# Embedding look-up, pairwise bilinear field interactions and a three-layer MLP

A Trainium2 kernel in raw Bass, and a series of changes to it. Each change is traced through the code, then its result is given.

The batch runs in four chunks of 512 rows, and the 40 fields form ten groups of four. Groups of hot fields are looked up by matmuls of one-hot `hot` slots against a table split into three bf16 parts, summed in `mlp_ps` and drained to `eT`; the other groups, and two of the four hot ones in the last chunk, are gathered by the Pool queue into `rows` and transposed into `eT` by the Vector engine. Each chunk has 50 quads: the TensorEngine's `transform` fills `tps`, the Vector engine multiplies it by `eT` into `prods`, and `reduce` sums the products into `zps`, which the Scalar engine drains to `zs` once per k-tile of at most eight quads. The MLP of the chunk before shares `mlp_ps` with the look-ups in an order fixed by `plan_sides`. Each engine has its own instruction stream, and counting semaphores such as `multiplied`, `reduced`, `hot_used` and `t_filled` order the engines.

## The inputs

The reference program's inputs, by name, type and shape:

~~~text
dense_ctx: float32 [2048, 16]
ids: int32 [2048, 40]
tbl_0: float32 [1000, 32]
tbl_1: float32 [1250, 32]
tbl_2: float32 [1000, 32]
tbl_3: float32 [12500, 32]
tbl_4: float32 [1000, 32]
tbl_5: float32 [125000, 32]
tbl_6: float32 [12500, 32]
tbl_7: float32 [1000, 32]
tbl_8: float32 [1000, 32]
tbl_9: float32 [12500, 32]
tbl_10: float32 [12500, 32]
tbl_11: float32 [1000, 32]
tbl_12: float32 [125000, 32]
tbl_13: float32 [1000, 32]
tbl_14: float32 [125000, 32]
tbl_15: float32 [1250, 32]
tbl_16: float32 [125000, 32]
tbl_17: float32 [1250, 32]
tbl_18: float32 [1000, 32]
tbl_19: float32 [1250, 32]
tbl_20: float32 [1000, 32]
tbl_21: float32 [125000, 32]
tbl_22: float32 [125000, 32]
tbl_23: float32 [1000, 32]
tbl_24: float32 [12500, 32]
tbl_25: float32 [125000, 32]
tbl_26: float32 [1000, 32]
tbl_27: float32 [12500, 32]
tbl_28: float32 [1250, 32]
tbl_29: float32 [12500, 32]
tbl_30: float32 [1250, 32]
tbl_31: float32 [1000, 32]
tbl_32: float32 [1000, 32]
tbl_33: float32 [1000, 32]
tbl_34: float32 [1000, 32]
tbl_35: float32 [1250, 32]
tbl_36: float32 [1000, 32]
tbl_37: float32 [1250, 32]
tbl_38: float32 [1000, 32]
tbl_39: float32 [1250, 32]
W_top1: float32 [796, 512]
b_top1: float32 [512]
W_top2: float32 [512, 256]
b_top2: float32 [256]
W_top3: float32 [256, 1]
L0_rec_W: float32 [780, 32, 32]
~~~

## The kernel

This version passes the check below.

~~~python
import math
from contextlib import ExitStack
import numpy as np
import concourse.bass as bass
from concourse import mybir
F32 = mybir.dt.float32
BF16 = mybir.dt.bfloat16
I32 = mybir.dt.int32
I16 = mybir.dt.int16
ACT = mybir.ActivationFunctionType
ALU = mybir.AluOpType
PART = 128
BATCH, FIELDS, EMB, DENSE = 2048, 40, 32, 16
HID1, HID2 = 512, 256
CHUNK = 512
CHUNKS = BATCH // CHUNK
Q = PART // EMB
GROUPS = FIELDS // Q
GATHERS = CHUNK // EMB
PAIRS = FIELDS * (FIELDS - 1) // 2
PER_KT = EMB // Q
DENSE_ROW = Q * (PER_KT - 1)
M1, M2 = HID1 // PART, HID2 // PART
MIXES = ((0, 1, 1, 1), (0, 0, 0, 1), (1, 1, 0, 0))
def plan_quads():
    quads = []
    for p in range(GROUPS // 2):
        c, g = 2 * p, 2 * p + 1
        mix = [("mix", p, k) for k in range(len(MIXES))]
        both = [[(0, g, ("group", c)), (1, g, mix[2]), (2, c, mix[1]), (3, c, mix[1])],
                [(0, c, ("group", g)), (1, c, mix[0]), (3, g, ("group", g)), (2, g, mix[2])]]
        of_c = [[(r, c, ("group", other)) for r in range(Q)] for other in range(c)]
        of_g = [[(r, g, ("group", other)) for r in range(Q)] for other in range(c)]
        quads += of_c + of_g[:2] + both + of_g[2:]
    return quads
def fields_of(tile):
    if tile[0] == "group":
        return [tile[1] * Q + q for q in range(Q)]
    return [(2 * tile[1] + side) * Q + q for q, side in enumerate(MIXES[tile[2]])]
def groups_in(tile):
    return {field // Q for field in fields_of(tile)}
QUAD = plan_quads()
QUADS = len(QUAD)
TOTAL = CHUNKS * QUADS
KT = -(-QUADS // PER_KT)
assert QUADS % PER_KT < PER_KT and {frozenset((g * Q + r, f)) for quad in QUAD for r, g, tile in quad for f in fields_of(tile)
                                    if f != g * Q + r} == {frozenset((a, b)) for b in range(FIELDS) for a in range(b)}
def groups_of(n):
    return {g for g in range(GROUPS) for _, moving, tile in QUAD[n] if g == moving or g in groups_in(tile)}
def mixed_of(n):
    return next((tile[1] for _, _, tile in QUAD[n] if tile[0] == "mix"), None)
def first_quad(g):
    return next(n for n in range(QUADS) if g in groups_of(n))
def last_quad(g):
    return [n for n in range(QUADS) if g in groups_of(n)][-1]
MIXED = [[n for n in range(QUADS) if mixed_of(n) == p] for p in range(GROUPS // 2)]
ROW_SLOTS, ET_SLOTS, PROD_SLOTS, IDS_SLOTS = 4, 14, 3, 3
PAIR_BANKS = 3
TRANSPOSE_AHEAD = 1
LOADS = [(0, 3), (3, 10), (10, 21), (21, 36), (36, QUADS)]
LAYERS = [(KT, M1), (M1, M2), (M2, 1)]
MLP_OUTS = M1 + M2 + 1
MLP_STEPS = [(layer_, m_, k_) for layer_, (ins_, outs_) in enumerate(LAYERS)
             for m_ in range(outs_) for k_ in range(ins_)]
def mlp_out(layer, m):
    return sum(outs for _, outs in LAYERS[:layer]) + m
HOT_ROWS = 1000
HOT_FIELDS = [0, 2, 4, 7, 8, 11, 13, 18, 20, 23, 26, 31, 32, 33, 34, 36]
PERM = HOT_FIELDS + [f for f in range(FIELDS) if f not in HOT_FIELDS]
HOT_GROUPS = len(HOT_FIELDS) // Q
HOT_COUNT = (4, 4, 4, 2)
HOTS = [(t, g) for t in range(CHUNKS) for g in range(HOT_COUNT[t])]
GATHERED = [(t, g) for t in range(CHUNKS) for g in range(HOT_COUNT[t], GROUPS)]
UNITS, PARTS_OF = 8, 3
HOT_SLOTS = 4
SPLITS = [(g, part) for g in range(HOT_GROUPS) for part in range(PARTS_OF - 1)]
def batches(t, steps):
    tiles = {}
    for step in steps:
        tiles.setdefault(step[1:4], []).append(step)
    made = []
    for at, tile in enumerate(tiles.values()):
        if t == CHUNKS - 1:
            starts = list(range(0, len(tile) - (at == 0), 2))
        else:
            starts = list(range(0, len(tile) - 1, 2)) if t > 1 else [0, 4] if at < 2 else [0]
        made += [tile[a:b] for a, b in zip(starts, starts[1:] + [len(tile)])]
    return made
CYCLES = [(0,)] + [(at, at + 1) for at in range(1, TOTAL - 1, 2)] + [(TOTAL - 1,)]
def plan_sides():
    sides = {at: [] for at in range(TOTAL)}
    for h, at in ((2, 0), (3, 2)):
        for u in range(UNITS):
            sides[at + u // HOT_SLOTS].append(("hot", h, u))
    own = HOT_COUNT[0]
    units = [("hot", h, u) for h in range(own, own + HOT_COUNT[1]) for u in range(UNITS)]
    for k, unit in enumerate(units):
        sides[UNITS_FROM + k // 3 * 4 + k % 3].append(unit)
    for t in range(1, CHUNKS):
        steps = batches(t, [("mlp", t - 1) + step for step in MLP_STEPS])
        hots = [h for h, (t_, _) in enumerate(HOTS) if t_ == t + 1]
        twos = range(t * QUADS + 1, (t + 1) * QUADS, 2)
        blocks = []
        for batch in steps:
            blocks.append(batch)
            if batch[-1][2] == 0 and batch[-1][3] < len(hots) and batch[-1][4] == KT - 1:
                blocks += [(hots[batch[-1][3]], u) for u in range(0, UNITS, 2)]
        assert len(blocks) <= len(twos)
        for at, block in zip(twos, blocks):
            if isinstance(block, tuple):
                h, u = block
                sides[at].append(("hot", h, u))
                sides[at + 1].append(("hot", h, u + 1))
            else:
                sides[at] += block
    for k, n in enumerate(EARLY_AT):
        sides[(CHUNKS - 1) * QUADS + n].append(("mlp", CHUNKS - 1, 0, 0, k))
    return sides
UNITS_FROM = 7
EARLY_AT = (41, 41, 43, 45, 47)
SIDES = plan_sides()
def plan_look_ups():
    parts = {at: [] for at in range(TOTAL)}
    spread = 0
    for at, items in SIDES.items():
        for kind, *step in items:
            if kind == "hot":
                for part in range(PARTS_OF):
                    if HOTS[step[0]][0] == 1:
                        parts[UNITS_FROM + spread // 9 * 4 + max(0, spread % 9 - 1) // 2].append((*step, part))
                        spread += 1
                    else:
                        parts[at].append((*step, part))
    return parts
LOOK_UPS = plan_look_ups()
EARLY = [("mlp", CHUNKS - 1, 0, 0, k) for k in range(len(EARLY_AT))]
def by_scalar(h, u):
    t, g = HOTS[h]
    return [g > 1 and u == 5, ((h - HOT_COUNT[0]) * UNITS + u) % 3 > 0, u % 2 == 1][min(t, 2)]
def made_until(h, u, scalar):
    return sum(by_scalar(h_, u_) == scalar for h_ in range(len(HOTS)) for u_ in range(UNITS) if (h_, u_) <= (h, u))
MADE_AHEAD = 4
MAKES = {at: [] for at in range(TOTAL)}
MAKES[0] = [(2, u) for u in range(HOT_SLOTS, UNITS)]
for unit in range(UNITS):
    MAKES[3 if by_scalar(3, unit) else 1 + unit // HOT_SLOTS].append((3, unit))
for side_at, items in SIDES.items():
    for item in items:
        if item[0] == "hot" and HOTS[item[1]][0] > 1:
            MAKES[side_at - MADE_AHEAD].append(item[1:])
        elif item[0] == "hot" and HOTS[item[1]][0] == 1:
            MAKES[side_at - (2 if by_scalar(*item[1:]) else 4)].append(item[1:])
def steps_of(at):
    return [item for item in SIDES[at] if item[0] == "mlp"]
def use_of(item):
    return ("hot", item[1]) if item[0] == "hot" else ("mlp", item[1], mlp_out(item[2], item[3]))
USES = list(dict.fromkeys([("hot", 0), ("hot", 1)] + [use_of(item) for at in SIDES for item in SIDES[at]]))
USE_BEFORE = dict(zip(USES[1:], USES))
LAST_MADE = {unit[0]: at for at, made in MAKES.items() for unit in made}
IDS_AT = {}
for later in range(IDS_SLOTS + 2, len(HOTS)):
    IDS_AT.setdefault(LAST_MADE[later - IDS_SLOTS] + 2, []).append(later)
MIXED_AT = {t * QUADS + first_quad(2 * p + 1) - (2 if p == 0 else 0): (t, p) for t in range(CHUNKS) for p in range(GROUPS // 2)
            if (t, p) != (0, 0)}
FIRST_MIXES = [(0, 0, 0, 1), (0, 1, 0, 3), (0, 2, 2, 4), (1, 0, 1, 2), (1, 0, 2, 4), (1, 1, 3, 4), (1, 2, 0, 2)]
assert all({q for side_, k_, a, b in FIRST_MIXES if (side_, k_) == (side, k) for q in range(a, b)} ==
           {q for q in range(Q) if MIXES[k][q] == side} for side in range(2) for k in range(len(MIXES)))
PARTS_AT = [0, 6, 11]
TWO_WORK, STEP_WORK, UNIT_WORK, PRODUCT_WORK = 4.25, 0.86, 0.62, 1.15
FIRST_AHEAD, LAST_AHEAD = 23, 6
def plan_work():
    now, halves, begins = 0, [], []
    for cycle in CYCLES:
        items = [item[0] for at in cycle for item in SIDES[at]]
        end = now + TWO_WORK * len(cycle) / 2 + STEP_WORK * items.count("mlp") + UNIT_WORK * items.count("hot")
        end = max(end, now + 2 * len(cycle) * PRODUCT_WORK)
        begins += [now, end - 3 * PRODUCT_WORK][:len(cycle)]
        halves += [now + 1.5 * PRODUCT_WORK, now + 2.5 * PRODUCT_WORK, end - PRODUCT_WORK, end][:2 * len(cycle)]
        now = end
    return halves, begins
def plan_gathers():
    _, begins = plan_work()
    needed = [begins[t * QUADS + first_quad(g) - TRANSPOSE_AHEAD] - LAST_AHEAD for t, g in GATHERED]
    due, now = [], -FIRST_AHEAD
    while len(due) < GATHERS * len(GATHERED):
        pace, k = min(((needed[k] - now) / (GATHERS * (k + 1) - len(due)), k) for k in range(len(due) // GATHERS, len(GATHERED)))
        due += [now + pace * i for i in range(GATHERS * (k + 1) - len(due))]
        now = needed[k]
    return due
HALVES_DONE, GATHERS_DUE = plan_work()[0], plan_gathers()
def halves_due(k, m):
    return sum(done <= GATHERS_DUE[k * GATHERS + m] for done in HALVES_DONE)
def units_due(k, m):
    return math.floor(2 * UNITS * (1 + GATHERS_DUE[k * GATHERS + m] / (FIRST_AHEAD - 5)))
def wait(engine, semaphore, count):
    if count > 0:
        engine.wait_ge(semaphore, count)
def hots_until(t, g):
    return HOTS.index((t, g)) + 1
def gathered_until(t, g):
    return sum(h <= (t, g) for h in GATHERED)
def build(nc, ids, bases, table, hot_ids, hot_table, dense, wt, w1, b1, w2, b2, w3, out):
    ctx = ExitStack()
    with ctx:
        def sb(name, shape, dt=F32):
            return ctx.enter_context(nc.sbuf_tensor(name, shape, dt))
        def sem(name):
            return ctx.enter_context(nc.semaphore(name))
        weights = sb("weights", [PART, QUADS, PART])
        rows = sb("rows", [PART, ROW_SLOTS, CHUNK])
        eT = sb("eT", [PART, ET_SLOTS + len(MIXES), CHUNK])
        prods = sb("prods", [PART, PROD_SLOTS, Q, CHUNK])
        zs = sb("zs", [PART, 2, KT, CHUNK])
        h1s = sb("h1s", [PART, M1, CHUNK])
        h2s = sb("h2s", [PART, M2, CHUNK])
        y_s = sb("y_s", [PART, CHUNK // Q])
        w1s = sb("w1s", [PART, KT, HID1])
        w2s = sb("w2s", [PART, M1, HID2])
        w3s = sb("w3s", [PART, M2])
        b1s = sb("b1s", [PART, M1])
        b2s = sb("b2s", [PART, M2])
        idx = sb("idx", [PART, GROUPS, CHUNKS, GATHERS], I32)
        base = sb("base", [PART, GROUPS], I32)
        dense_s = sb("dense_s", [DENSE, CHUNK])
        ids16 = sb("ids16", [PART, IDS_SLOTS, Q, CHUNK], I16)
        code = sb("code", [PART, UNITS], I32)
        minus_code = sb("minus_code", [PART, UNITS])
        ones = sb("ones", [PART, 1])
        hot = sb("hot", [PART, HOT_SLOTS, Q, CHUNK], BF16)
        parts = sb("parts", [PART, HOT_GROUPS, PARTS_OF, Q * UNITS * EMB], BF16)
        select = sb("select", [PART, EMB + DENSE_ROW])
        place = sb("place", [DENSE, Q, EMB])
        tps = ctx.enter_context(nc.psum_tensor("tps", [PART, PAIR_BANKS, 2, CHUNK], F32))
        zps = ctx.enter_context(nc.psum_tensor("zps", [PART, CHUNK], F32))
        mlp_ps = ctx.enter_context(nc.psum_tensor("mlp_ps", [PART, CHUNK], F32))
        spare = zs[:, :, :, :].rearrange("p a k c -> p (a k c)")
        group_cols = Q * UNITS * EMB
        raw_parts = [spare[:, g * group_cols:(g + 1) * group_cols] for g in range(HOT_GROUPS)]
        part_of = [[parts[:, g, part, :] for part in range(PARTS_OF)] for g in range(HOT_GROUPS)]
        between_banks = [mlp_ps[:, :]] * MLP_OUTS
        last_banks = [mlp_ps[:, :]] + [tps[:, at // 2, at % 2, :] for at in range(MLP_OUTS - 1)]
        ids_loaded = sem("ids_loaded")
        ids_based = sem("ids_based")
        rows_gathered = [sem(f"rows_gathered{s}") for s in range(ROW_SLOTS)]
        w_loaded = [sem(f"w_loaded{s}") for s in range(len(LOADS))]
        hot_ids_loaded = [sem(f"hot_ids_loaded{s}") for s in range(IDS_SLOTS)]
        hot_table_loaded = [sem(f"hot_table_loaded{g}") for g in range(HOT_GROUPS)]
        rounded = sem("rounded")
        remainder = sem("remainder")
        hot_made_dve = sem("hot_made_dve")
        hot_made_act = sem("hot_made_act")
        codes_turned = sem("codes_turned")
        distances = sem("distances")
        hot_used = sem("hot_used")
        hot_drained = sem("hot_drained")
        code_built = sem("code_built")
        consts_built = sem("consts_built")
        place_built = sem("place_built")
        mlp_loaded = sem("mlp_loaded")
        dense_loaded = sem("dense_loaded")
        transposed = sem("transposed")
        mixed = sem("mixed")
        mixed_first = sem("mixed_first")
        t_filled = sem("t_filled")
        multiplied = sem("multiplied")
        reduced = sem("reduced")
        z_drained = sem("z_drained")
        mlp_filled = sem("mlp_filled")
        mlp_drained = sem("mlp_drained")
        y_stored = sem("y_stored")
        gather_order = list(dict.fromkeys(g for _, g in GATHERED))
        def based_at(g):
            return gather_order.index(g) + 1
        def slot_free(engine, k):
            if k >= ET_SLOTS:
                t, g = divmod(k - ET_SLOTS, GROUPS)
                engine.wait_ge(multiplied, 2 * (t * QUADS + last_quad(g) + 1))
        def slot_of(t, g):
            return (t * GROUPS + g) % ET_SLOTS
        def group_there(engine, t, g):
            if g < HOT_COUNT[t]:
                engine.wait_ge(hot_drained, hots_until(t, g))
            else:
                engine.wait_ge(transposed, gathered_until(t, g))
        def groups_there(engine, t, n):
            for g in sorted(groups_of(n)):
                if first_quad(g) == n:
                    group_there(engine, t, g)
        block = ctx.enter_context(nc.Block())
        @block.sync
        def _(sp):
            def load_ids(h):
                t, g = HOTS[h]
                if h >= IDS_SLOTS:
                    wait(sp, hot_made_dve, made_until(h - IDS_SLOTS, UNITS - 1, False))
                    wait(sp, hot_made_act, made_until(h - IDS_SLOTS, UNITS - 1, True))
                sp.dma_start(ids16[:, h % IDS_SLOTS].rearrange("p q c -> p (q c)"),
                             hot_ids[0, g, t].partition_broadcast(PART)).then_inc(hot_ids_loaded[h % IDS_SLOTS], 16)
            def load_dense(t):
                wait(sp, reduced, (t - 1) * QUADS + PER_KT * (KT - 1) + 1)
                sp.dma_start(dense_s[:, :], dense[:, t * CHUNK:(t + 1) * CHUNK]).then_inc(dense_loaded, 16)
            def load_weights(a, b):
                for (from_, to), loaded in list(zip(LOADS, w_loaded))[a:b]:
                    sp.dma_start(weights[:, from_:to, :], wt[:, from_:to, :]).then_inc(loaded, 16)
            def mix(t, p):
                for g in (2 * p, 2 * p + 1):
                    group_there(sp, t, g)
                t_, p_ = divmod(t * len(MIXED) + p - 1, len(MIXED))
                wait(sp, multiplied, 2 * (t_ * QUADS + MIXED[p_][-1] + 1))
                for k, sides in enumerate(MIXES):
                    for side in range(2):
                        part = slice(EMB * sides.index(side), EMB * (sides.index(side) + sides.count(side)))
                        sp.dma_start(eT[part, ET_SLOTS + k, :],
                                     eT[part, slot_of(t, 2 * p + side), :]).then_inc(mixed, 16)
            def load_table(g):
                sp.dma_start(raw_parts[g], hot_table[:, g]).then_inc(hot_table_loaded[g], 16)
            sp.dma_start(idx[:], ids).then_inc(ids_loaded, 16)
            sp.dma_start(base[:], bases).then_inc(ids_loaded, 16)
            load_table(0)
            load_ids(0)
            load_table(1)
            load_ids(1)
            load_weights(0, 1)
            load_table(2)
            load_ids(2)
            load_table(3)
            load_weights(1, 2)
            load_ids(3)
            load_weights(2, len(LOADS))
            load_ids(4)
            for dst, src in ((w1s, w1), (w2s, w2), (w3s, w3), (b1s, b1), (b2s, b2)):
                sp.dma_start(dst[:], src).then_inc(mlp_loaded, 16)
            load_dense(0)
            for at in range(TOTAL):
                for h in IDS_AT.get(at, []):
                    load_ids(h)
                if at in MIXED_AT:
                    mix(*MIXED_AT[at])
                if at > 0 and at % QUADS == 0:
                    load_dense(at // QUADS)
        @block.gpsimd
        def _(pool):
            pool.iota(code[:, :], pattern=[[1, UNITS]], base=0, channel_multiplier=UNITS).then_inc(code_built, 1)
            pool.memset(place[:, :, :], 0.0).then_inc(place_built, 1)
            pool.wait_ge(place_built, 1)
            pool.affine_select(out=place[:, :, DENSE_ROW:], in_=place[:, :, DENSE_ROW:], compare_op=ALU.not_equal,
                               fill=1.0, base=0, pattern=[[-Q, Q], [-1, Q]],
                               channel_multiplier=1).then_inc(place_built, 1)
            for k, (t, g) in enumerate(GATHERED):
                wait(pool, ids_based, based_at(g))
                wait(pool, transposed, k - ROW_SLOTS + 1)
                for m in range(GATHERS):
                    if m in PARTS_AT:
                        if GATHERS_DUE[k * GATHERS + m] < 0:
                            wait(pool, hot_used, units_due(k, m))
                        else:
                            wait(pool, multiplied, halves_due(k, m))
                    pool.indirect_dma_start(
                        rows[:, k % ROW_SLOTS, m * EMB:(m + 1) * EMB], None, table,
                        bass.IndirectOffsetOnAxis(ap=idx[:, g, t, m:m + 1], axis=0),
                    ).then_inc(rows_gathered[k % ROW_SLOTS], 16)
        @block.scalar
        def _(act):
            def split_at(g, part):
                return SPLITS.index((g, part)) + 1
            def drain_z(t, kt):
                if t == 0 and kt == 0:
                    act.wait_ge(remainder, len(SPLITS))
                act.wait_ge(reduced, t * QUADS + min((kt + 1) * PER_KT, QUADS))
                act.activation(zs[:, t % 2, kt, :], zps[:, :], ACT.Copy).then_inc(z_drained, 1)
            def drain_mlp(t, banks, layer, m):
                out_tile = mlp_out(layer, m)
                act.wait_ge(mlp_filled, t * MLP_OUTS + out_tile + 1)
                if layer < 2:
                    dst, bias = [(h1s, b1s), (h2s, b2s)][layer]
                    act.activation(dst[:, m, :], banks[out_tile], ACT.Relu,
                                   bias=bias[:, m:m + 1]).then_inc(mlp_drained, 1)
                else:
                    wait(act, y_stored, t * 16)
                    act.activation(y_s[:, :], banks[out_tile][:, 0:CHUNK // Q],
                                   ACT.Copy).then_inc(mlp_drained, 1)
                    act.wait_ge(mlp_drained, t * MLP_OUTS + MLP_OUTS)
                    act.dma_start(out[0:1, t * CHUNK:(t + 1) * CHUNK].rearrange("o (q b) -> (o q) b", q=Q),
                                  y_s[0:PART:EMB, :]).then_inc(y_stored, 16)
            def round_part(g, part):
                if part == 0:
                    act.wait_ge(hot_table_loaded[g], 16)
                else:
                    act.wait_ge(remainder, split_at(g, part - 1))
                act.activation(part_of[g][part], raw_parts[g], ACT.Copy).then_inc(rounded, 1)
            def make_unit(h, u):
                if u == [by_scalar(h, u_) for u_ in range(UNITS)].index(True):
                    act.wait_ge(hot_ids_loaded[h % IDS_SLOTS], 16 * (h // IDS_SLOTS + 1))
                act.wait_ge(hot_used, h * UNITS + u - HOT_SLOTS + 1)
                columns = hot[:, (h * UNITS + u) % HOT_SLOTS].rearrange("p q c -> p (q c)")
                act.activation(columns, ids16[:, h % IDS_SLOTS].rearrange("p q c -> p (q c)"), ACT.Abs,
                               bias=minus_code[:, u:u + 1]).then_inc(distances, 1)
                act.wait_ge(distances, made_until(h, u, True))
                act.activation(columns, columns, ACT.Relu, scale=-1.0, bias=ones[:, 0:1]).then_inc(hot_made_act, 1)
            def mix_first(side):
                act.wait_ge(hot_drained, side + 1)
                for side_, k, a, b in FIRST_MIXES:
                    if side_ == side:
                        part = slice(EMB * a, EMB * b)
                        act.activation(eT[part, ET_SLOTS + k, :], eT[part, slot_of(0, side), :],
                                       ACT.Copy).then_inc(mixed_first, 1)
            def drain_hot(h):
                t, g = HOTS[h]
                act.wait_ge(hot_used, (h + 1) * UNITS)
                slot_free(act, t * GROUPS + g)
                act.activation(eT[:, slot_of(t, g), :], mlp_ps[:, :], ACT.Copy).then_inc(hot_drained, 1)
            def drain_sums(at):
                if at >= 0 and (at % QUADS == QUADS - 1 or at % QUADS % PER_KT == PER_KT - 1):
                    drain_z(at // QUADS, at % QUADS // PER_KT)
            def drain_tiles(steps):
                for _, t, layer, m, k in steps:
                    if k == LAYERS[layer][0] - 1:
                        drain_mlp(t, between_banks, layer, m)
            round_part(0, 0)
            round_part(0, 1)
            act.wait_ge(code_built, 1)
            act.activation(minus_code[:, :], code[:, :], ACT.Copy, scale=-1.0).then_inc(codes_turned, 1)
            round_part(1, 0)
            round_part(1, 1)
            round_part(2, 0)
            drain_hot(0)
            mix_first(0)
            drain_hot(1)
            round_part(2, 1)
            mix_first(1)
            round_part(3, 0)
            act.wait_ge(codes_turned, 1)
            act.wait_ge(consts_built, 2 + Q)
            make_unit(2, 5)
            round_part(3, 1)
            for cycle in CYCLES:
                at = cycle[0]
                if at == QUADS + 1:
                    act.wait_ge(mlp_loaded, 16 * 5)
                units = [unit for quad in cycle for unit in MAKES[quad] if by_scalar(*unit) and unit != (2, 5)]
                for unit in units:
                    if HOTS[unit[0]][0] < 2:
                        make_unit(*unit)
                drain_tiles(steps_of(at))
                drain_sums(at - 1)
                if len(cycle) == 2:
                    drain_sums(at)
                for kind, *step in [item for quad in cycle for item in SIDES[quad]]:
                    if kind == "hot" and step[1] == UNITS - 1:
                        drain_hot(step[0])
                for unit in units:
                    if HOTS[unit[0]][0] > 1:
                        make_unit(*unit)
            drain_z(CHUNKS - 1, KT - 1)
            for layer, (_, outs) in enumerate(LAYERS):
                for m in range(outs):
                    drain_mlp(CHUNKS - 1, last_banks, layer, m)
            act.wait_ge(y_stored, 16 * CHUNKS)
        @block.vector
        def _(dve):
            def rest(g, part):
                dve.wait_ge(rounded, SPLITS.index((g, part)) + 1)
                if part == 1:
                    dve.wait_ge(remainder, SPLITS.index((g, 0)) + 1)
                dst = raw_parts[g] if part == 0 else part_of[g][2]
                dve.tensor_tensor(dst, raw_parts[g], part_of[g][part], ALU.subtract).then_inc(remainder, 1)
            def make_unit(h, u):
                if h == 0 and u == 0:
                    dve.wait_ge(code_built, 1)
                if u == [by_scalar(h, u_) for u_ in range(UNITS)].index(False):
                    dve.wait_ge(hot_ids_loaded[h % IDS_SLOTS], 16 * (h // IDS_SLOTS + 1))
                wait(dve, hot_used, h * UNITS + u - HOT_SLOTS + 1)
                dve.tensor_scalar(hot[:, (h * UNITS + u) % HOT_SLOTS], ids16[:, h % IDS_SLOTS],
                                  code[:, u:u + 1], None, ALU.is_equal).then_inc(hot_made_dve, 1)
            def transpose(k):
                t, g = GATHERED[k]
                dve.wait_ge(rows_gathered[k % ROW_SLOTS], (k // ROW_SLOTS + 1) * (16 * GATHERS))
                slot_free(dve, t * GROUPS + g)
                dve.transpose(eT[:, slot_of(t, g), :], rows[:, k % ROW_SLOTS, :]).then_inc(transposed, 1)
            dve.wait_ge(ids_loaded, 32)
            for g in gather_order:
                group = idx[:, g].rearrange("p t m -> p (t m)")
                dve.tensor_tensor(group, group, base[:, g:g + 1].to_broadcast([PART, CHUNKS * GATHERS]),
                                  ALU.add).then_inc(ids_based, 1)
            dve.memset(select[:, :], 0.0).then_inc(consts_built, 1)
            dve.wait_ge(consts_built, 1)
            for q in range(Q):
                dve.memset(select[EMB * q:EMB * (q + 1), DENSE_ROW + q:DENSE_ROW + q + 1],
                           1.0).then_inc(consts_built, 1)
            dve.memset(ones[:, :], 1.0).then_inc(consts_built, 1)
            rest(0, 0)
            for u in range(2):
                make_unit(0, u)
            rest(0, 1)
            for u in range(2, UNITS):
                make_unit(0, u)
                if u == 4:
                    rest(1, 0)
            rest(1, 1)
            for u in range(UNITS):
                make_unit(1, u)
            rest(2, 0)
            for u in range(HOT_SLOTS):
                make_unit(2, u)
            rest(2, 1)
            done = 0
            for at in range(TOTAL):
                t, n = divmod(at, QUADS)
                ahead = min(at + TRANSPOSE_AHEAD, TOTAL - 1)
                ahead = (ahead // QUADS, max(max(groups_of(n)) for n in range(ahead % QUADS + 1)))
                while done < len(GATHERED) and GATHERED[done] <= ahead:
                    transpose(done)
                    done += 1
                groups_there(dve, t, n)
                if mixed_of(n) is not None:
                    if at < 2:
                        dve.wait_ge(mixed_first, len(FIRST_MIXES))
                    else:
                        dve.wait_ge(mixed, 16 * 2 * len(MIXES) * (t * len(MIXED) + mixed_of(n)))
                for half in range(2):
                    a, b = [slot_of(t, tile[1]) if tile[0] == "group" else ET_SLOTS + tile[2]
                            for _, _, tile in QUAD[n][2 * half:2 * half + 2]]
                    tiles = eT[:, a, :].unsqueeze(1).to_broadcast([PART, 2, CHUNK]) if a == b else eT[:, a:b + 1:b - a, :]
                    dve.wait_ge(t_filled, 2 * at + half + 1)
                    dve.tensor_tensor(prods[:, at % PROD_SLOTS, 2 * half:2 * half + 2, :],
                                      tps[:, (2 * at + half) % PAIR_BANKS, :, :], tiles, ALU.mult).then_inc(multiplied, 1)
                if at == 0:
                    rest(3, 0)
                for unit in MAKES[at]:
                    if not by_scalar(*unit):
                        make_unit(*unit)
                if at == 0:
                    rest(3, 1)
        @block.tensor
        def _(pe):
            def transform(at):
                t, n = divmod(at, QUADS)
                if t == 0 and n in [a for a, _ in LOADS]:
                    pe.wait_ge(w_loaded[[a for a, _ in LOADS].index(n)], 16)
                groups_there(pe, t, n)
                for half in range(2):
                    wait(pe, multiplied, 2 * at + half - PAIR_BANKS + 1)
                    for bank, (r, g, _) in enumerate(QUAD[n][2 * half:2 * half + 2]):
                        part = slice(EMB * r, EMB * (r + 1))
                        last = pe.matmul(tps[:, (2 * at + half) % PAIR_BANKS, bank, :], weights[part, n, :],
                                         eT[part, slot_of(t, g), :], start=True, stop=True)
                    last.then_inc(t_filled, 1)
            def add_dense(t):
                pe.wait_ge(dense_loaded, 16 * (t + 1))
                if t == 0:
                    pe.wait_ge(place_built, 2)
                for r in range(Q):
                    pe.matmul(zps[EMB * r:EMB * (r + 1), :], place[:, r, :],
                              dense_s[:, :], start=True, stop=False)
            def reduce(at):
                t, n = divmod(at, QUADS)
                kt, slot = divmod(n, PER_KT)
                if slot == 0:
                    wait(pe, z_drained, t * KT + kt)
                    if kt == KT - 1:
                        add_dense(t)
                pe.wait_ge(multiplied, 2 * at + 2)
                off = DENSE_ROW - Q * slot
                for bank, (r, _, _) in enumerate(QUAD[n]):
                    last = pe.matmul(zps[EMB * r:EMB * (r + 1), :], select[:, off:off + EMB],
                                     prods[:, at % PROD_SLOTS, bank, :],
                                     start=kt < KT - 1 and slot == 0, stop=slot == PER_KT - 1 or n == QUADS - 1)
                last.then_inc(reduced, 1)
            def bank_free(use):
                kind, *before = USE_BEFORE[use]
                if kind == "hot":
                    pe.wait_ge(hot_drained, before[0] + 1)
                else:
                    pe.wait_ge(mlp_drained, before[0] * MLP_OUTS + before[1] + 1)
            def look_up(h, u, part):
                t, g = HOTS[h]
                at = h * UNITS + u
                if part == 0:
                    if u == 0 and h > 0:
                        bank_free(("hot", h))
                    if by_scalar(h, u):
                        pe.wait_ge(hot_made_act, made_until(h, u, True))
                    else:
                        pe.wait_ge(hot_made_dve, made_until(h, u, False))
                if t == 0 and u == 0:
                    if part < 2:
                        pe.wait_ge(rounded, SPLITS.index((g, part)) + 1)
                    else:
                        pe.wait_ge(remainder, SPLITS.index((g, 1)) + 1)
                for q in range(Q):
                    col = (q * UNITS + u) * EMB
                    last = pe.matmul(mlp_ps[EMB * q:EMB * (q + 1), :], part_of[g][part][:, col:col + EMB],
                                     hot[:, at % HOT_SLOTS, q, :], start=u == 0 and part == 0,
                                     stop=u == UNITS - 1 and part == PARTS_OF - 1)
                if part == PARTS_OF - 1:
                    last.then_inc(hot_used, 1)
            def look_ups(at):
                for step in LOOK_UPS[at]:
                    look_up(*step)
            def mlp(t, banks, layer, m, k):
                out_tile = mlp_out(layer, m)
                if k == 0 and banks is between_banks:
                    bank_free(("mlp", t, out_tile))
                if m == 0 and layer > 0:
                    pe.wait_ge(mlp_drained, t * MLP_OUTS + mlp_out(layer - 1, k) + 1)
                if layer == 0 and m == 0:
                    pe.wait_ge(z_drained, t * KT + k + 1)
                end = k == LAYERS[layer][0] - 1
                if layer < 2:
                    last = pe.matmul(banks[out_tile], [w1s, w2s][layer][:, k, m * PART:(m + 1) * PART],
                                     [zs[:, t % 2, k, :], h1s[:, k % M1, :]][layer], start=k == 0, stop=end)
                else:
                    for q in range(Q):
                        last = pe.matmul(banks[out_tile][EMB * q:EMB * q + 1, 0:CHUNK // Q], w3s[:, k:k + 1],
                                         h2s[:, k, q * CHUNK // Q:(q + 1) * CHUNK // Q], start=k == 0, stop=end)
                if end:
                    last.then_inc(mlp_filled, 1)
            for h in range(2):
                for u in range(UNITS):
                    for part in range(PARTS_OF):
                        look_up(h, u, part)
            pe.wait_ge(consts_built, 1 + Q)
            for cycle in CYCLES:
                at = cycle[0]
                steps = steps_of(at)
                if at == QUADS + 1:
                    pe.wait_ge(mlp_loaded, 16 * 5)
                together = len(steps) > 0
                transform(at)
                if not together and at > 0:
                    reduce(at - 1)
                for _, t, layer, m, k in steps:
                    mlp(t, between_banks, layer, m, k)
                look_ups(at)
                if len(cycle) == 2:
                    transform(at + 1)
                if together:
                    reduce(at - 1)
                if len(cycle) == 2:
                    reduce(at)
                    look_ups(at + 1)
            reduce(TOTAL - 1)
            wait(pe, mlp_drained, (CHUNKS - 1) * MLP_OUTS)
            for layer, (ins, outs) in enumerate(LAYERS):
                for k in range(ins):
                    for m in range(outs):
                        if ("mlp", CHUNKS - 1, layer, m, k) not in EARLY:
                            mlp(CHUNKS - 1, last_banks, layer, m, k)
def kernel(**inputs):
    import concourse.bacc as bacc
    from concourse.bass_utils import run_bass_kernel_spmd
    x = {name: np.asarray(a) for name, a in inputs.items()}
    ids = x["ids"][:, PERM].reshape(CHUNKS, GATHERS, EMB, GROUPS, Q).transpose(4, 2, 3, 0, 1)
    ids = ids.reshape(PART, GROUPS, CHUNKS, GATHERS)
    tables = [x[f"tbl_{f}"] for f in range(FIELDS)]
    first = np.cumsum([0] + [len(a) for a in tables[:-1]], dtype=np.int32)
    bases = np.repeat(first[PERM].reshape(GROUPS, Q).T, EMB, axis=0)
    hot_ids = np.ascontiguousarray(x["ids"][:, HOT_FIELDS]).view(np.int16)
    hot_ids = hot_ids.reshape(CHUNKS, CHUNK, HOT_GROUPS, Q, 2).transpose(4, 2, 0, 3, 1)
    hot_table = np.zeros((HOT_GROUPS, Q, PART * UNITS, EMB), tables[0].dtype)
    for at, f in enumerate(HOT_FIELDS):
        hot_table[at // Q, at % Q, :HOT_ROWS] = tables[f]
    hot_table = hot_table.reshape(HOT_GROUPS, Q, PART, UNITS * EMB).transpose(2, 0, 1, 3)
    number = {}
    for a in range(FIELDS):
        for b in range(a + 1, FIELDS):
            number[a, b] = len(number)
    w = x["L0_rec_W"]
    wt = np.zeros((Q, EMB, QUADS, Q, EMB), w.dtype)
    w1 = np.zeros((KT, PART, HID1), x["W_top1"].dtype)
    met = set()
    for n in range(QUADS):
        for r, g, tile in QUAD[n]:
            for q, place in enumerate(fields_of(tile)):
                a, b = PERM[place], PERM[g * Q + r]
                if a == b or number[min(a, b), max(a, b)] in met:
                    continue
                met.add(number[min(a, b), max(a, b)])
                k = number[min(a, b), max(a, b)]
                wt[r, :, n, q, :] = w[k].T if a < b else w[k]
                w1[n // PER_KT, EMB * r + Q * (n % PER_KT) + q] = x["W_top1"][k]
    for d in range(DENSE):
        w1[KT - 1, EMB * (d // Q) + DENSE_ROW + d % Q] = x["W_top1"][PAIRS + d]
    arrays = {
        "ids": ids,
        "bases": bases,
        "table": np.concatenate(tables),
        "hot_ids": hot_ids.reshape(2, HOT_GROUPS, CHUNKS, Q * CHUNK),
        "hot_table": hot_table.reshape(PART, HOT_GROUPS, Q * UNITS * EMB),
        "dense": x["dense_ctx"].T,
        "wt": wt.reshape(PART, QUADS, PART),
        "w1": w1.transpose(1, 0, 2),
        "b1": x["b_top1"].reshape(M1, PART).T,
        "w2": x["W_top2"].reshape(M1, PART, HID2).transpose(1, 0, 2),
        "b2": x["b_top2"].reshape(M2, PART).T,
        "w3": x["W_top3"].reshape(M2, PART).T,
    }
    arrays = {f"in_{name}": np.ascontiguousarray(a) for name, a in arrays.items()}
    nc = bacc.Bacc("TRN2", target_bir_lowering=False, num_devices=1)
    aps = {name: nc.dram_tensor(name, a.shape, mybir.dt.from_np(a.dtype), kind="ExternalInput").ap()
           for name, a in arrays.items()}
    out = nc.dram_tensor("out_y", (BATCH, 1), F32, kind="ExternalOutput").ap()
    build(nc, aps["in_ids"], aps["in_bases"], aps["in_table"], aps["in_hot_ids"],
          aps["in_hot_table"], aps["in_dense"], aps["in_wt"],
          aps["in_w1"], aps["in_b1"], aps["in_w2"], aps["in_b2"], aps["in_w3"], out.rearrange("b o -> o b"))
    r = run_bass_kernel_spmd(nc, [arrays], core_ids=[0])
    return r.results[0]["out_y"]
~~~

## The check

Each version is built for the chip and then run in the instruction-level simulator with its race detector on. The run must end, and the outputs must be finite and agree with the reference within bounds. A version can fail by a data race (a PSUM bank conflict among them), a semaphore race, a deadlock, NaN or inf, wrong values, a read of memory that it has not written, or a refusal by the build. The simulator fills memory that was never written with NaN and refuses most reads of bytes that still belong to an earlier tile.

## Change 1, to the kernel above

~~~diff
--- before.py
+++ after.py
@@ -68,7 +68,7 @@
 HOT_FIELDS = [0, 2, 4, 7, 8, 11, 13, 18, 20, 23, 26, 31, 32, 33, 34, 36]
 PERM = HOT_FIELDS + [f for f in range(FIELDS) if f not in HOT_FIELDS]
 HOT_GROUPS = len(HOT_FIELDS) // Q
-HOT_COUNT = (4, 4, 4, 2)
+HOT_COUNT = (4, 4, 4, 4)
 HOTS = [(t, g) for t in range(CHUNKS) for g in range(HOT_COUNT[t])]
 GATHERED = [(t, g) for t in range(CHUNKS) for g in range(HOT_COUNT[t], GROUPS)]
 UNITS, PARTS_OF = 8, 3
@@ -83,7 +83,7 @@
         if t == CHUNKS - 1:
             starts = list(range(0, len(tile) - (at == 0), 2))
         else:
-            starts = list(range(0, len(tile) - 1, 2)) if t > 1 else [0, 4] if at < 2 else [0]
+            starts = list(range(0, len(tile) - 1, 2)) if HOT_COUNT[t + 1] < HOT_GROUPS else [0, 4] if at < 2 else [0]
         made += [tile[a:b] for a, b in zip(starts, starts[1:] + [len(tile)])]
     return made
 CYCLES = [(0,)] + [(at, at + 1) for at in range(1, TOTAL - 1, 2)] + [(TOTAL - 1,)]
@@ -165,7 +165,8 @@
 FIRST_MIXES = [(0, 0, 0, 1), (0, 1, 0, 3), (0, 2, 2, 4), (1, 0, 1, 2), (1, 0, 2, 4), (1, 1, 3, 4), (1, 2, 0, 2)]
 assert all({q for side_, k_, a, b in FIRST_MIXES if (side_, k_) == (side, k) for q in range(a, b)} ==
            {q for q in range(Q) if MIXES[k][q] == side} for side in range(2) for k in range(len(MIXES)))
-PARTS_AT = [0, 6, 11]
+PARTS_AT = list(range(GATHERS))
+IN_FLIGHT = 2
 TWO_WORK, STEP_WORK, UNIT_WORK, PRODUCT_WORK = 4.25, 0.86, 0.62, 1.15
 FIRST_AHEAD, LAST_AHEAD = 23, 6
 def plan_work():
@@ -190,6 +191,9 @@
 HALVES_DONE, GATHERS_DUE = plan_work()[0], plan_gathers()
 def halves_due(k, m):
     return sum(done <= GATHERS_DUE[k * GATHERS + m] for done in HALVES_DONE)
+def landed(k, m):
+    i = k * GATHERS + m - IN_FLIGHT
+    return i // GATHERS % ROW_SLOTS, 16 * (i // GATHERS // ROW_SLOTS * GATHERS + i % GATHERS + 1)
 def units_due(k, m):
     return math.floor(2 * UNITS * (1 + GATHERS_DUE[k * GATHERS + m] / (FIRST_AHEAD - 5)))
 def wait(engine, semaphore, count):
@@ -351,6 +355,9 @@
                 wait(pool, transposed, k - ROW_SLOTS + 1)
                 for m in range(GATHERS):
                     if m in PARTS_AT:
+                        if k * GATHERS + m >= IN_FLIGHT:
+                            slot, count = landed(k, m)
+                            pool.wait_ge(rows_gathered[slot], count)
                         if GATHERS_DUE[k * GATHERS + m] < 0:
                             wait(pool, hot_used, units_due(k, m))
                         else:
~~~

The change has all four groups of hot fields in the last chunk looked up, where two of them were gathered, and makes the Pool queue wait, before each gather, for the gather `IN_FLIGHT` places earlier. Two things are to be checked: whether the `rows_gathered` count from `landed` can be reached only once the gather it names has landed, and whether the last chunk's added units fit the order that `plan_sides` gives `mlp_ps`.

Every gather of group `k` ends in `.then_inc(rows_gathered[k % ROW_SLOTS], 16)`, so for `k` = 0 the gathers `m` = 0 and `m` = 1 both add 16 to `rows_gathered[0]`. `k * GATHERS + m >= IN_FLIGHT` is first true at `m` = 2, so gather 1 does not wait for gather 0. At `m` = 2, `landed` has `i` = 0 and returns slot 0 and 16 * (0 + 0 + 1) = 16. The Trainium skill's DMA page says that all 16 engines post their own +1 and finish independently. With both gathers in flight, 16 can be ten arrivals of one and six of the other, so the wait does not name gather 0.

For `t` = 2, `batches` makes 2 + 2 + 5 = 9 batches, and four hot groups add 16 blocks: 25 blocks for the 25 entries of `twos`. That order fits.

On a chip the rows stay safe, since `transpose` still waits for all 256 counts and the new wait only paces the queue. The wait itself is a semaphore race.

Verdict: it fails with a semaphore race.

Result: the version failed with a semaphore race.

~~~text
SemaphoreRace: Pool (I-303) waits for semaphore $102 rows_gathered0 >= 16, which can be met by Pool (I-297) (incremented it to 16) and also by Pool (I-300) (incremented it to 32): on hardware the wait may pass after either.
~~~

## Change 2, to the kernel above

~~~diff
--- before.py
+++ after.py
@@ -137,6 +137,8 @@
 def by_scalar(h, u):
     t, g = HOTS[h]
     return [g > 1 and u == 5, ((h - HOT_COUNT[0]) * UNITS + u) % 3 > 0, u % 2 == 1][min(t, 2)]
+def looked_up_at(h, u):
+    return next(at for at in range(TOTAL) if (h, u, PARTS_OF - 1) in LOOK_UPS[at])
 def made_until(h, u, scalar):
     return sum(by_scalar(h_, u_) == scalar for h_ in range(len(HOTS)) for u_ in range(UNITS) if (h_, u_) <= (h, u))
 MADE_AHEAD = 4
@@ -147,7 +149,7 @@
 for side_at, items in SIDES.items():
     for item in items:
         if item[0] == "hot" and HOTS[item[1]][0] > 1:
-            MAKES[side_at - MADE_AHEAD].append(item[1:])
+            MAKES[side_at - MADE_AHEAD + (not by_scalar(*item[1:]))].append(item[1:])
         elif item[0] == "hot" and HOTS[item[1]][0] == 1:
             MAKES[side_at - (2 if by_scalar(*item[1:]) else 4)].append(item[1:])
 def steps_of(at):
@@ -191,7 +193,7 @@
 def halves_due(k, m):
     return sum(done <= GATHERS_DUE[k * GATHERS + m] for done in HALVES_DONE)
 def units_due(k, m):
-    return math.floor(2 * UNITS * (1 + GATHERS_DUE[k * GATHERS + m] / (FIRST_AHEAD - 5)))
+    return math.floor(2 * (UNITS - 1) * (1 + GATHERS_DUE[k * GATHERS + m] / (FIRST_AHEAD - 5)))
 def wait(engine, semaphore, count):
     if count > 0:
         engine.wait_ge(semaphore, count)
@@ -252,6 +254,7 @@
         codes_turned = sem("codes_turned")
         distances = sem("distances")
         hot_used = sem("hot_used")
+        hot_filled = sem("hot_filled")
         hot_drained = sem("hot_drained")
         code_built = sem("code_built")
         consts_built = sem("consts_built")
@@ -275,6 +278,15 @@
             if k >= ET_SLOTS:
                 t, g = divmod(k - ET_SLOTS, GROUPS)
                 engine.wait_ge(multiplied, 2 * (t * QUADS + last_quad(g) + 1))
+        def unit_free(engine, h, u):
+            h_, u_ = divmod(h * UNITS + u - HOT_SLOTS, UNITS)
+            if h_ >= 0 and HOTS[h_][0] == 0:
+                if u_ == UNITS - 1:
+                    engine.wait_ge(hot_filled, h_ + 1)
+                else:
+                    engine.wait_ge(hot_used, h_ * (UNITS - 1) + u_ + 1)
+            elif h_ >= 0:
+                engine.wait_ge(t_filled, looked_up_at(h_, u_) + 2)
         def slot_of(t, g):
             return (t * GROUPS + g) % ET_SLOTS
         def group_there(engine, t, g):
@@ -297,7 +309,7 @@
                 sp.dma_start(ids16[:, h % IDS_SLOTS].rearrange("p q c -> p (q c)"),
                              hot_ids[0, g, t].partition_broadcast(PART)).then_inc(hot_ids_loaded[h % IDS_SLOTS], 16)
             def load_dense(t):
-                wait(sp, reduced, (t - 1) * QUADS + PER_KT * (KT - 1) + 1)
+                wait(sp, reduced, t * KT)
                 sp.dma_start(dense_s[:, :], dense[:, t * CHUNK:(t + 1) * CHUNK]).then_inc(dense_loaded, 16)
             def load_weights(a, b):
                 for (from_, to), loaded in list(zip(LOADS, w_loaded))[a:b]:
@@ -366,7 +378,7 @@
             def drain_z(t, kt):
                 if t == 0 and kt == 0:
                     act.wait_ge(remainder, len(SPLITS))
-                act.wait_ge(reduced, t * QUADS + min((kt + 1) * PER_KT, QUADS))
+                act.wait_ge(reduced, t * KT + kt + 1)
                 act.activation(zs[:, t % 2, kt, :], zps[:, :], ACT.Copy).then_inc(z_drained, 1)
             def drain_mlp(t, banks, layer, m):
                 out_tile = mlp_out(layer, m)
@@ -391,7 +403,7 @@
             def make_unit(h, u):
                 if u == [by_scalar(h, u_) for u_ in range(UNITS)].index(True):
                     act.wait_ge(hot_ids_loaded[h % IDS_SLOTS], 16 * (h // IDS_SLOTS + 1))
-                act.wait_ge(hot_used, h * UNITS + u - HOT_SLOTS + 1)
+                unit_free(act, h, u)
                 columns = hot[:, (h * UNITS + u) % HOT_SLOTS].rearrange("p q c -> p (q c)")
                 act.activation(columns, ids16[:, h % IDS_SLOTS].rearrange("p q c -> p (q c)"), ACT.Abs,
                                bias=minus_code[:, u:u + 1]).then_inc(distances, 1)
@@ -406,7 +418,7 @@
                                        ACT.Copy).then_inc(mixed_first, 1)
             def drain_hot(h):
                 t, g = HOTS[h]
-                act.wait_ge(hot_used, (h + 1) * UNITS)
+                act.wait_ge(hot_filled, h + 1)
                 slot_free(act, t * GROUPS + g)
                 act.activation(eT[:, slot_of(t, g), :], mlp_ps[:, :], ACT.Copy).then_inc(hot_drained, 1)
             def drain_sums(at):
@@ -469,7 +481,7 @@
                     dve.wait_ge(code_built, 1)
                 if u == [by_scalar(h, u_) for u_ in range(UNITS)].index(False):
                     dve.wait_ge(hot_ids_loaded[h % IDS_SLOTS], 16 * (h // IDS_SLOTS + 1))
-                wait(dve, hot_used, h * UNITS + u - HOT_SLOTS + 1)
+                unit_free(dve, h, u)
                 dve.tensor_scalar(hot[:, (h * UNITS + u) % HOT_SLOTS], ids16[:, h % IDS_SLOTS],
                                   code[:, u:u + 1], None, ALU.is_equal).then_inc(hot_made_dve, 1)
             def transpose(k):
@@ -565,7 +577,8 @@
                     last = pe.matmul(zps[EMB * r:EMB * (r + 1), :], select[:, off:off + EMB],
                                      prods[:, at % PROD_SLOTS, bank, :],
                                      start=kt < KT - 1 and slot == 0, stop=slot == PER_KT - 1 or n == QUADS - 1)
-                last.then_inc(reduced, 1)
+                if slot == PER_KT - 1 or n == QUADS - 1:
+                    last.then_inc(reduced, 1)
             def bank_free(use):
                 kind, *before = USE_BEFORE[use]
                 if kind == "hot":
@@ -592,7 +605,9 @@
                     last = pe.matmul(mlp_ps[EMB * q:EMB * (q + 1), :], part_of[g][part][:, col:col + EMB],
                                      hot[:, at % HOT_SLOTS, q, :], start=u == 0 and part == 0,
                                      stop=u == UNITS - 1 and part == PARTS_OF - 1)
-                if part == PARTS_OF - 1:
+                if part == PARTS_OF - 1 and u == UNITS - 1:
+                    last.then_inc(hot_filled, 1)
+                elif part == PARTS_OF - 1 and t == 0:
                     last.then_inc(hot_used, 1)
             def look_ups(at):
                 for step in LOOK_UPS[at]:
~~~

The change thins the increments of `reduced` and `hot_used`, adds `hot_filled`, and has `unit_free` wait on `t_filled` for units after the first chunk. Two things are to be checked: whether every remaining wait on `hot_used` and `reduced` names the count its event now gives, and whether `t_filled` at `looked_up_at(h_, u_) + 2` implies that the look-ups reading that `hot` slot have finished.

`hot_used` now grows only for `t == 0` and `u` below 7, seven per group. `unit_free` asks for `h_ * (UNITS - 1) + u_ + 1`, `units_due` stays within 13 of the first 14, and unit 7 has `hot_filled`. `reduced` grows by seven per chunk, as `t * KT + kt + 1` and `t * KT` expect. Those counts hold.

`transform` runs `last.then_inc(t_filled, 1)` inside `for half in range(2)`, so quad n brings `t_filled` to 2n + 2. Unit (4, 1) has its third part in `LOOK_UPS[9]`: spread 5 gives 7 + 4 // 2. Unit (4, 5) takes the same slot, 37 % 4 = 33 % 4 = 1, and the Scalar engine waits for 9 + 2 = 11, which the first half of quad 5 reaches.

Its other latest wait on the TensorEngine is in `drain_z(0, 0)`, for `reduce(7)`. That covers unit (4, 4), whose slot is read in `look_ups(7)`, but `look_ups(9)` is issued after it. The `ACT.Abs` write to `hot` is unordered with the reads of unit (4, 1), a data race.

Verdict: it fails with a data race.

Result: the version failed with a data race.

~~~text
RaceCondition: Single-core race (core 0)
WRITE(hot) without proper synchronization with prior op READ(hot) which is PE instruction #481, but this WRITE is only synchronized with PE instructions through #464.
Prior Instruction I-3750 :  PE Matmult out=[dt.float32@mlp_ps_set:[[512, 32], [1, 512]]] in=[dt.bfloat16@hot_set+2048:[[8192, 128], [1, 512]], dt.bfloat16@parts_set+2080:[[12288, 128], [1, 32]]] start_tensor_calc=False stop_tensor_calc=False tile_size=(128, 32) tile_position=(0, 0) 
Current Instruction I-1727 : ACT Activation wait:S[t_filled]>=11 out=[dt.bfloat16@hot_set+2048:[[8192, 128], [1, 2048]]] in=[dt.int16@ids16_set+2048:[[6144, 128], [1, 2048]], dt.float32@minus_code_set+5:[[8, 128], [1, 1]], 1, 0] func=ActivationFunctionType.Abs  update:S[distances]++1
~~~

## Change 3, to the kernel above

~~~diff
--- before.py
+++ after.py
@@ -521,7 +521,8 @@
                     a, b = [slot_of(t, tile[1]) if tile[0] == "group" else ET_SLOTS + tile[2]
                             for _, _, tile in QUAD[n][2 * half:2 * half + 2]]
                     tiles = eT[:, a, :].unsqueeze(1).to_broadcast([PART, 2, CHUNK]) if a == b else eT[:, a:b + 1:b - a, :]
-                    dve.wait_ge(t_filled, 2 * at + half + 1)
+                    if half == 0:
+                        dve.wait_ge(t_filled, at + 1)
                     dve.tensor_tensor(prods[:, at % PROD_SLOTS, 2 * half:2 * half + 2, :],
                                       tps[:, (2 * at + half) % PAIR_BANKS, :, :], tiles, ALU.mult).then_inc(multiplied, 1)
                 if at == 0:
@@ -544,7 +545,7 @@
                         part = slice(EMB * r, EMB * (r + 1))
                         last = pe.matmul(tps[:, (2 * at + half) % PAIR_BANKS, bank, :], weights[part, n, :],
                                          eT[part, slot_of(t, g), :], start=True, stop=True)
-                    last.then_inc(t_filled, 1)
+                last.then_inc(t_filled, 1)
             def add_dense(t):
                 pe.wait_ge(dense_loaded, 16 * (t + 1))
                 if t == 0:
~~~

The change increments `t_filled` once per quad, on the last matmul of `transform`, and has the Vector engine wait for it once, before the quad's first product. Two things are to be checked: whether both halves of `transform` can finish without a product of the same quad, given `PAIR_BANKS`, and whether the one increment implies that the first half's matmuls into `tps` are also complete.

`transform` waits with `wait(pe, multiplied, 2 * at + half - PAIR_BANKS + 1)`. With `PAIR_BANKS` = 3, half 0 asks for 2 * at - 2, all products through quad `at` - 2, and half 1 for 2 * at - 1, which adds the first product of quad `at` - 1. That product waits for `t_filled` of `at`, which quad `at` - 1 gives. Neither half needs a product of its own quad, so the single increment can always come.

`last` is now the second matmul of half 1, the fourth of the quad, and `t_filled` stands at `at` + 1 when it completes. The Trainium skill's PSUM page says that matmuls start and complete in program order, and that an increment attached to the matmul fires on its completion. The three matmuls before it, half 0's two included, have therefore written `tps`.

The Vector engine waits for `at + 1` at `half == 0`, and its second product follows in the same stream behind that wait. Both products read finished banks, and no other line waits for `t_filled`.

Verdict: it passes the check.

Result: the version passed the check.

## Change 4, to the kernel above

~~~diff
--- before.py
+++ after.py
@@ -366,7 +366,7 @@
             def drain_z(t, kt):
                 if t == 0 and kt == 0:
                     act.wait_ge(remainder, len(SPLITS))
-                act.wait_ge(reduced, t * QUADS + min((kt + 1) * PER_KT, QUADS))
+                act.wait_ge(reduced, t * KT + kt + 1)
                 act.activation(zs[:, t % 2, kt, :], zps[:, :], ACT.Copy).then_inc(z_drained, 1)
             def drain_mlp(t, banks, layer, m):
                 out_tile = mlp_out(layer, m)
~~~

The change has `drain_z` wait for a count of `reduced` that grows by one per k-tile, in place of one that grows by one per quad. Two things are to be checked: whether `reduced` reaches `t * KT + kt + 1` only after the last `reduce` of that k-tile has written `zps`, and whether `reduce` starts the next k-tile only after `z_drained` shows `zps` copied.

`reduce` ends every quad with `last.then_inc(reduced, 1)`, so k-tile 0, quads 0 to 7, is complete at a count of 8. `drain_z(0, 0)` now waits for 0 * 7 + 0 + 1 = 1, which `reduce(0)` gives. The Scalar engine's waits ahead of it add little: `drain_hot(3)` needs `hot_used` at 32, from `look_ups(3)`, which is issued after `reduce(2)`, and `remainder` belongs to the Vector engine. Nothing orders the copy out of `zps` after `reduce(3)` to `reduce(7)`.

`reduce(4)`, whose one wait is for `multiplied` at 10, writes all four quadrants of `zps` while the copy may be reading the same bank. The Trainium skill's PSUM page says that the hardware does not arbitrate this: it raises a collision error and the read can be wrong. The copy can also take a sum that lacks quads.

At slot 0 `wait(pe, z_drained, t * KT + kt)` still holds quad 8 behind a finished copy, but that copy is the early one. The read of `zps` races with the writes of its own k-tile.

Verdict: it fails with a data race.

Result: the version failed with a data race.

~~~text
PsumBankConflict: PSUM bank conflict (core 0): Activation READ(zps) and the earlier PE WRITE(zps) both use PSUM bank 6, partitions 0-31, and nothing orders them: the earlier instruction is PE instruction #425 and engine Activation is only synchronized with PE instructions through #412. Two engines may not access one 2048-byte PSUM bank within the same 32-partition quadrant at the same time, reads included and whether or not their bytes overlap (here partitions 0-31 on PE and 0-127 on Activation): the bank is one single-ported RAM per partition and the hardware does not arbitrate. On trn2 the NEFF runs to completion and NRT reports TRAINIUM_NC_ERROR_TYPE_PSUM_COLLISION (NRT_EXEC_COMPLETED_WITH_ERR, code 1004), a colliding read can return corrupted data and a colliding Activation or DVE write is mostly dropped; measured for every pairing of a PE write, an Activation read or write and a DVE read or write in one block, clean across quadrants and across banks. Order the two with a semaphore wait, or put them on different banks. (neuron-cc's scheduler fences such pairs, in a pass concourse does not run; Tile serializes the accesses to each PSUM bank.)
[cut]
~~~
